# A change to a kernel

A Trainium2 kernel in raw Bass. Each change is traced through the code before it is run; then its result is given, and at the end why.

## The inputs

The reference program's inputs, by name, type and shape:

~~~text
x: float32 [6250, 128]
src: int32 [200000]
dst: int32 [200000]
L0_gnn_kernel: float32 [256, 128]
L0_gnn_bias: float32 [128]
L1_gnn_Wq: float32 [128, 128]
L1_gnn_bq: float32 [128]
L1_gnn_Wk: float32 [128, 128]
L1_gnn_bk: float32 [128]
L1_gnn_Wv: float32 [128, 128]
L1_gnn_bv: float32 [128]
L1_gnn_gamma: float32 [128]
L1_gnn_beta: float32 [128]
~~~

## The kernel

This version passes the check below. Parts that the changes do not touch are left out, as marked.

~~~python
from contextlib import ExitStack
import numpy as np
import concourse.bass as bass
from concourse import mybir
P = 128
FP32 = mybir.dt.float32
BF16 = mybir.dt.bfloat16
FP16 = mybir.dt.float16
I32 = mybir.dt.int32
ALU = mybir.AluOpType
ACT = mybir.ActivationFunctionType
AX = mybir.AxisListType
N_NODES = 6250
N_EDGES = 200000
D = 128
HEADS = 8
HEAD_DIM = D // HEADS
W = D + HEADS
BINS = -(-N_NODES // P)
NODE_SLOTS = BINS * P
LAST_NODES = N_NODES - (BINS - 1) * P
FULL = N_EDGES // P
TAIL = N_EDGES - FULL * P
COLS = FULL + 2
PAD_SRC = (1 << 14) - 1
T = 122
CHUNKS = -(-COLS // T)
BLK = 8
JS = 16
RB = 4
RANK_GROUPS = -(-BINS // RB)
PB = 6
OB = 42
ROWLEN = RB * T
BIG = 32768
tiles_of = lambda k: min(T, COLS - k * T)
pieces = lambda n, m: [(a, min(a + m, n)) for a in range(0, n, m)]
G = 3
slot_tiles = lambda k: -(-(min((k + 1) * T * P, N_EDGES) - k * T * P) // P)
cuts0 = lambda k: slot_tiles(k) + BINS - 1
groups0 = lambda k: -(-cuts0(k) // G)
members = lambda k, g: min(G, cuts0(k) - g * G)
INC = G * groups0(0) + 2
RING0 = 64
OHR = 6
GLOT = 4
GSEMS = 18
ROW = 3 * D + 2
W0 = D + 1
PAIRS = -(-BINS // 2)
LOT = 8
LOTS = -(-BINS // LOT)
TILES = (N_EDGES + BINS * (P - 1)) // P
RUN = T * P
CAPT = -(-(N_EDGES + RUN + P) // P)
LOCAL = P * P + RUN
RUN_LOT = 12
GROUPS = -(-TILES // G)
TT = 13
SLOT_TILES = TT * P
assert GROUPS * G <= SLOT_TILES and slot_tiles(0) + 1 <= P
assert SLOT_TILES - N_EDGES // P <= P
REGS = 24
RING1 = 8
NT = 4
NODE_STEPS = -(-BINS // NT)
class Count:
    def __init__(self, sem):
        self.sem, self.n = sem, 0
    def inc(self, ins, by=1):
        ins.then_inc(self.sem, by)
        self.n += by
        return self.n
def build(nc, x, src, dst, k0, b0, wq, bq, wk, bk, wv, bv, gamma, beta, out):
    def sb(name, shape, dt):
        return nc.sbuf_tensor(name, shape, dt).__enter__()
    def sbp(phase, name, shape, dt):
        return phase.enter_context(nc.sbuf_tensor(name, shape, dt))
    def sem(name):
        return nc.semaphore(name).__enter__()
# ... lines 81 to 88 stand in the diff
    kv_d = dram("kv_table", [NODE_SLOTS, 2 * D], FP32)
    bank = [nc.psum_tensor(f"bank{i}", [P, 512], FP32).__enter__() for i in range(8)]
    ident = sb("ident", [P, P], FP32)
    identb = sb("identb", [P, P], BF16)
    iota1 = sb("iota1", [P, P], FP32)
    stats = sb("stats", [P, BINS, 6], FP32)
    mv = sb("mv", [P, BINS, 2], FP32)
    rstd = sb("rstd", [P, BINS], FP32)
    nbias = sb("nbias", [P, BINS], FP32)
    k0_s = sb("k0_s", [P, 2, D], FP32)
    wn = sb("wn", [P, 3, D], FP32)
    wT = sb("wT", [P, 3, D], FP32)
    acc = sb("acc", [P, BINS, W], FP32)
    placed = ExitStack()
    vT = sbp(placed, "vT", [P, CHUNKS, P], FP32)
    nat_row = sbp(placed, "nat_row", [P, TT], I32)
    sorting = ExitStack()
    bin_b = sbp(sorting, "bin_b", [P, COLS], FP16)
    pcs = sbp(sorting, "pcs", [P, 2, COLS], FP16)
    lb = sbp(sorting, "lb", [P, CHUNKS, BINS + 1], FP32)
    ones_b = sbp(sorting, "ones_b", [P, P], FP16)
    earlier = sbp(sorting, "earlier", [P, P], FP16)
    rank_w = sbp(sorting, "rank_w", [P, P], FP16)
    sel = sbp(sorting, "sel", [2 * RANK_GROUPS, RANK_GROUPS, P], FP16)
    iota_b = sbp(sorting, "iota_b", [P, BINS, OB], FP16)
    iota_l = sbp(sorting, "iota_l", [P, P], FP16)
    tcol = sbp(sorting, "tcol", [P, 1], FP32)
    tcol_less = sbp(sorting, "tcol_less", [P, 1], FP32)
    tcol_b = sbp(sorting, "tcol_b", [P, 1], BF16)
    iota_i = sbp(sorting, "iota_i", [P, INC], FP32)
    iota_256 = sbp(sorting, "iota_256", [P, INC], FP32)
    bin_at = sbp(sorting, "bin_at", [P, BINS], FP32)
    tile_id = sbp(sorting, "tile_id", [P, TT], FP32)
    got = sbp(sorting, "got", [P, RING0, ROW], BF16)
    xs0 = got[:, :, :].rearrange("p a b -> p (a b)")[:, 0:2 * BINS * D].bitcast(FP32)\
        .rearrange("p (n f) -> p n f", f=D)
    s_zero = sem("s_zero")
    s_x = sem("s_x")
    quads = pieces(TT, 4)
    s_nat = [sem(f"s_nat{i}") for i in range(len(quads))]
    zeros = vT[:, :, :].rearrange("p a b -> p (a b)")
    zero_h = zeros[0:2 * RANK_GROUPS, 0:ROWLEN // 2].bitcast(FP16)
    with ExitStack() as phase:
        src_i = sbp(phase, "src_i", [P, COLS], I32)
        dst_e = sbp(phase, "dst_e", [P, COLS], I32)
        tmp_i = sbp(phase, "tmp_i", [P, COLS], I32)
        s_wl = sem("s_wl")
        s_pad = sem("s_pad")
        s_edge = sem("s_edge")
        s_zset = sem("s_zset")
        s_xpad = sem("s_xpad")
        with nc.Block() as block:
            c_pool = Count(sem("s_const"))
            @block.sync
            def _(sp):
                sp.wait_ge(s_pad, 2)
                with nc.allow_non_contiguous_dma("the last edges, one to a partition"):
                    for a, t in ((src, src_i), (dst, dst_e)):
                        sp.dma_start(t[:, 0:FULL], a[0:FULL * P].rearrange("(p c) -> p c", c=FULL))\
                          .then_inc(s_edge, 16)
                        sp.dma_start(t[0:TAIL, FULL:FULL + 1],
                                     a[FULL * P:N_EDGES].rearrange("(p c) -> p c", c=1)).then_inc(s_edge, 16)
                sp.wait_ge(s_xpad, 1)
                head = (BINS - 1) * P
                sp.dma_start(xs0[:, 0:BINS - 1, :],
                             x[0:head, :].rearrange("(n p) f -> p n f", p=P)).then_inc(s_x, 16)
                sp.dma_start(xs0[0:LAST_NODES, BINS - 1, :], x[head:N_NODES, :]).then_inc(s_x, 16)
            @block.scalar
            def _(a):
                for i, w in enumerate((wq, wk, wv)):
                    a.dma_start(wn[:, i, :], w).then_inc(s_wl, 16)
                a.dma_start(k0_s[:, :, :], k0.rearrange("(t p) f -> p t f", p=P)).then_inc(s_wl, 16)
                a.wait_ge(s_wl, 16 * 4)
            @block.gpsimd
            def _(g):
                iota = lambda t, **k: c_pool.inc(g.iota(t, allow_small_or_imprecise_dtypes=True, **k))
                iota(iota_b[:, :, :], pattern=[[1, BINS], [0, OB]], base=0, channel_multiplier=0)
                c_pool.inc(g.memset(earlier[:, :], 1.0))
                c_pool.inc(g.memset(ident[:, :], 0.0))
                c_pool.inc(g.memset(ones_b[:, :], 1.0))
                after(g, c_pool)
                c_pool.inc(g.affine_select(out=ident[:, :], in_=ident[:, :], compare_op=ALU.not_equal,
                                           fill=1.0, base=0, pattern=[[-1, P]], channel_multiplier=1))
                c_pool.inc(g.affine_select(out=earlier[:, :], in_=earlier[:, :], compare_op=ALU.is_gt, fill=0.0,
                                           base=0, pattern=[[1, P]], channel_multiplier=-1))
                g.memset(zeros, 0.0).then_inc(s_zset, 1)
# ... lines 175 to 205 left out
    with ExitStack() as phase:
        table = lambda name, shape, dt: sbp(phase, name, [P] + shape, dt)
        oh = table("oh", [2, BINS, T], FP16)
        cnt_b = table("cnt_b", [BINS], FP16)
        n_of = sbp(phase, "n_of", [BINS, 1], I32)
        nbc_i = sbp(phase, "nbc_i", [BINS, 2], I32)
        nbc = sbp(phase, "nbc", [BINS, 2], FP16)
        lbs = sbp(phase, "lbs", [BINS, CHUNKS], FP32)
        lbs_i = sbp(phase, "lbs_i", [BINS, 1], I32)
        lb2_i = sbp(phase, "lb2_i", [BINS, 2], I32)
# ... lines 216 to 218 left out
        base_i = sbp(phase, "base_i", [BINS, T], I32)
        hl_i = sbp(phase, "hl_i", [BINS, 2, T], I32)
        hl = sbp(phase, "hl", [BINS, 2, 2, T], FP16)
        rows = sbp(phase, "rows", [2 * RANK_GROUPS, 2, RB, T], FP16)
        posg = table("posg", [RANK_GROUPS, T], FP32)
        pos = table("pos", [T], FP32)
        pos_i = table("pos_i", [T], I32)
        dig_i = table("dig_i", [3, T], I32)
        dig = table("dig", [3, T], FP16)
        oh_j = table("oh_j", [JS, T], FP16)
        oh_w = table("oh_w", [BLK, T], FP16)
        pw = table("pw", [2, BLK, T], FP16)
# ... lines 231 to 234 left out
        v_i = table("v_i", [P], I32)
        dst0 = table("dst0", [2, P], I32)
        vt_i = table("vt_i", [P], I32)
        rT = table("rT", [P], BF16)
        te_i = table("te_i", [BINS - 1], I32)
        te = table("te", [BINS - 1], FP32)
        cmp = table("cmp", [2, BINS - 1], FP32)
        cuts = table("cuts", [2], FP32)
        lohi = table("lohi", [2], FP32)
        since = table("since", [INC], FP32)
        pick = table("pick", [INC], BF16)
        binT = table("binT", [BLK, JS], BF16)
        negx = table("negx", [2, INC], FP32)
        slot_f = sbp(phase, "slot_f", [1, INC], I32)
        slot_row = sbp(phase, "slot_row", [1, 2, INC], I32)
        bin0_row = sbp(phase, "bin0_row", [1, 2, INC], I32)
        away = table("away", [2, G, P], BF16)
        oh0 = table("oh0", [OHR, G, P], BF16)
        hn = table("hn", [2, 2, D], FP32)
        hT = table("hT", [2, 2, P], FP32)
        rest = table("rest", [4, 2, D], FP32)
        hk3 = table("hk3", [2 * LOT, ROW], BF16)
        reach = oh[:, :, :, :].rearrange("p a b t -> p (a b t)").bitcast(FP32)[:, 0:TT * BINS]\
            .rearrange("p (n m) -> p n m", m=BINS)
        cum = table("cum", [BINS], FP32)
        nb = table("nb", [BINS], FP32)
        run_row = sbp(phase, "run_row", [1, 2, 2, BINS], I32)
        end_row = sbp(phase, "end_row", [1, BINS], I32)
        tl_i = table("tl_i", [BINS], I32)
        tl = table("tl", [BINS], FP32)
        tend = table("tend", [BINS], FP32)
        step_b = table("step_b", [BINS], FP32)
        ones_t = table("ones_t", [BINS], FP32)
        bt_f = table("bt_f", [TT], FP32)
        bt_i = table("bt_i", [TT], I32)
        moved = table("moved", [TT], FP32)
        s_more = sem("s_more")
        s_num = sem("s_num")
        s_wT = sem("s_wT")
        s_wTr = sem("s_wTr")
        s_var0 = sem("s_var0")
        s_root0 = sem("s_root0")
        s_ln0 = sem("s_ln0")
        s_hn = sem("s_hn")
        s_tr0 = sem("s_tr0")
        s_hT0 = sem("s_hT0")
        s_hk = sem("s_hk")
        s_hi = sem("s_hi")
        s_rest = sem("s_rest")
        s_mid = sem("s_mid")
        s_lo = sem("s_lo")
        s_hkw = sem("s_hkw")
        s_oh = sem("s_oh")
        s_cnt = sem("s_cnt")
        s_cntb = sem("s_cntb")
        s_pre = sem("s_pre")
        s_nb = sem("s_nb")
        s_lb = sem("s_lb")
        s_lbr = sem("s_lbr")
        s_pread = sem("s_pread")
        s_base = sem("s_base")
        s_bw = [sem(f"s_bw{i}") for i in range(2)]
        s_row = [sem(f"s_row{i}") for i in range(2)]
        s_rank = sem("s_rank")
        s_rankr = sem("s_rankr")
        s_val = sem("s_val")
        s_plc = sem("s_plc")
        s_low = sem("s_low")
        s_v = sem("s_v")
        s_dst = sem("s_dst")
        s_vt = sem("s_vt")
        s_vTs = sem("s_vTs")
        s_inc = sem("s_inc")
        s_x0 = sem("s_x0")
        s_rows = sem("s_rows")
        s_away = sem("s_away")
        s_oh0 = sem("s_oh0")
        s_g = [sem(f"s_g{i}") for i in range(GSEMS)]
        s_m0 = sem("s_m0")
        s_a0 = sem("s_a0")
        s_btab = sem("s_btab")
        s_bw2 = sem("s_bw2")
        s_bof = sem("s_bof")
        s_bins = sem("s_bins")
# ... lines 319 to 325 stand in the diff
        steps = [(k, a, b) for k in range(CHUNKS) for a, b in pieces(tiles_of(k), PB)]
        step0 = [sum(len(pieces(tiles_of(i), PB)) for i in range(k)) for k in range(CHUNKS + 1)]
        bins_of = pieces(BINS, RB)
        share = lambda i, n: bins_of[i * RANK_GROUPS // n:(i + 1) * RANK_GROUPS // n] if i < n else []
        group0 = [sum(groups0(i) for i in range(k)) for k in range(CHUNKS + 1)]
        tile0 = [sum(slot_tiles(i) for i in range(k)) for k in range(CHUNKS + 1)]
        added = [sum(cuts0(i) for i in range(k)) + g * G for k in range(CHUNKS) for g in range(groups0(k))]
        lots_of = lambda k: pieces(slot_tiles(k), GLOT)
        lot0 = [sum(len(lots_of(i)) for i in range(k)) for k in range(CHUNKS + 1)]
        lot_size = [b - a for k in range(CHUNKS) for a, b in lots_of(k)]
        arrived = lambda n: 16 * sum(lot_size[n % GSEMS:n + 1:GSEMS])
        last_use = lambda k, t: group0[k] + min((t + BINS - 1) // G, groups0(k) - 1)
        def where(tile):
            k = max(i for i in range(CHUNKS) if tile0[i] <= tile)
            return k, tile - tile0[k]
        step_at = lambda g, n: [i for i in range(n) if 1 + 3 * i // 2 == g]
        stage_at = lambda n, j: 1 + 3 * n // 2 + 2 * j
        turn_groups = lambda k: max(groups0(k - 1) if k else 0,
                                    stage_at(len(pieces(tiles_of(k), PB)), 4) if k < CHUNKS else 0)
        nodes = lambda u: range(2 * u, min(2 * u + 2, BINS))
        first_ranks = [(4 + i, bins_of[a:b]) for i, (a, b) in enumerate(pieces(RANK_GROUPS, 3))]
        NEXT = 4 + len(first_ranks)
        assert NEXT + step0[1] >= PAIRS + 5
        with nc.Block() as block:
            @block.sync
            def _(sp):
                sp.wait_ge(s_zset, 1)
# ... lines 353 to 369 stand in the diff
                    if k >= 2:
                        sp.wait_ge(s_row[k % 2], 16 * (k // 2))
                    sp.dma_start(base_d[k % 2, :, 0:BINS, 0:m].rearrange("l b t -> b l t"), hl[:, k % 2, :, 0:m])\
                      .then_inc(s_bw[k % 2], 16)
                    sp.wait_ge(s_bw[k % 2], 16 * (k // 2 + 1))
                    if k >= 2:
                        sp.wait_ge(s_rank, RANK_GROUPS * (k - 1))
                    sp.dma_start(rows[:, k % 2, :, :].rearrange("q b t -> q (b t)"),
                                 base_d[k % 2, :, :, :].rearrange("l (g b) t -> (l g) (b t)", b=RB))\
                      .then_inc(s_row[k % 2], 16)
                def numbers(row, top):
                    _, regs = nc.values_load_multi_w_load_instructions(
                        row, engines=[mybir.EngineType.SP], min_val=0, max_val=top,
                        skip_runtime_bounds_check_because="counts of at most N_EDGES edges, beside a bin's start")
                    return regs
                def append_runs(k):
# ... lines 386 to 399 stand in the diff
                        begin = numbers(run_row[0:1, k % 2, 0, a:b], RUN)
                        to = numbers(run_row[0:1, k % 2, 1, a:b], (BINS - 1) * CAPT * P + N_EDGES)
# ... lines 402 to 409 stand in the diff
                    if k + 2 < CHUNKS:
                        base_rows(k + 2)
                    append_runs(k)
                sp.wait_ge(s_ends, 1)
                sp.wait_ge(s_cp[(CHUNKS - 1) % 2], 16 * BINS * ((CHUNKS - 1) // 2 + 1))
                for a, b in pieces(BINS, 2 * RUN_LOT):
                    to = numbers(end_row[0:1, a:b], (BINS - 1) * CAPT * P + N_EDGES)
                    for i in range(b - a):
                        sp.dma_start(bins_d[bass.ds(to[i], P)], bins_d[BINS * CAPT * P:BINS * CAPT * P + P])\
                          .then_inc(s_end, 16)
                sp.wait_ge(s_btab, 1)
                with nc.allow_non_contiguous_dma("one tile's bin to a partition"):
                    sp.dma_start(bin_d.rearrange("(c p) -> p c", p=P), bt_i[:, :]).then_inc(s_bw2, 16)
                sp.wait_ge(s_bw2, 16)
            @block.gpsimd
            def _(g):
                c = Count(sem("s_gc"))
                iota = lambda t, **k: c.inc(g.iota(t, allow_small_or_imprecise_dtypes=True, **k))
                c.inc(g.memset(sel[:, :, :], 0.0))
                c.inc(g.memset(hk3[:, :, 3 * D:ROW], 0.0))
                iota(iota_i[:, :], pattern=[[1, INC]], base=0, channel_multiplier=0)
                iota(iota_256[:, :], pattern=[[256, INC]], base=0, channel_multiplier=0)
                after(g, c)
                c.inc(g.affine_select(out=sel[:, :, :], in_=sel[:, :, :], compare_op=ALU.not_equal,
                                      fill=128.0, base=0, pattern=[[-1, RANK_GROUPS], [0, P]],
                                      channel_multiplier=1))
                c.inc(g.memset(hk3[:, :, 3 * D:3 * D + 1], 1.0))
                after(g, c)
                c.inc(g.affine_select(out=sel[:, :, :], in_=sel[:, :, :], compare_op=ALU.not_equal,
                                      fill=1.0, base=-RANK_GROUPS, pattern=[[-1, RANK_GROUPS], [0, P]],
                                      channel_multiplier=1))
                c.inc(g.affine_select(out=rank_w[:, :], in_=earlier[:, :], compare_op=ALU.not_equal,
                                      fill=float(BIG), base=0, pattern=[[-1, P]], channel_multiplier=1))
                c.inc(g.tensor_copy(identb[:, :], ident[:, :]))
                c.inc(g.tensor_copy(tcol_b[:, :], tcol[:, :]))
                iota(bin_at[:, :], pattern=[[CAPT, BINS]], base=0, channel_multiplier=0)
                iota(tile_id[:, :], pattern=[[P, TT]], base=0, channel_multiplier=1)
                after(g, c)
                g.sem_inc(s_more, 1)
                hk_view = hk_d.rearrange("(n p) f -> p n f", p=P)
                for m in range(LOTS):
                    n0, n1 = m * LOT, min((m + 1) * LOT, BINS)
                    g.wait_ge(s_lo, -(-n1 // 2))
                    g.dma_start(hk_view[:, n0:n1, :], hk3[:, m % 2 * LOT:m % 2 * LOT + n1 - n0, :])\
                     .then_inc(s_hkw, 16)
                g.wait_ge(s_hkw, 16 * LOTS)
                for k in range(CHUNKS):
                    g.wait_ge(s_dst, k + 1)
                    for m, (a, b) in enumerate(lots_of(k)):
                        if tile0[k] + b - 1 >= RING0:
                            g.wait_ge(s_m0, last_use(*where(tile0[k] + b - 1 - RING0)) + 1)
                        for t in range(a, b):
# ... lines 462 to 474 stand in the diff
            def _(v):
                c = Count(sem("s_v2"))
                iota_p = bank[3][:, 0:P]
                def one_hot(o, io, numbers):
                    n, m = o.shape[1], o.shape[2]
                    return v.tensor_tensor(out=o, in0=io[:, 0:n, 0:m],
                                           in1=numbers.unsqueeze(1).to_broadcast([P, n, m]), op=ALU.is_equal)
                def bins_one_hot(k, parts=range(3)):
                    lots = pieces(tiles_of(k), OB)
                    if k >= 2 and parts[0] == 0:
                        v.wait_ge(s_rank, RANK_GROUPS * (k - 1))
                    for j in parts:
                        if j < len(lots):
                            a, b = lots[j]
                            o, number = oh[:, k % 2, :, a:b], bin_b[:, k * T + a:k * T + b]
                            if k < 3:
                                ins = one_hot(o, iota_b, number)
                            else:
                                shape = [P, BINS, b - a]
                                ins = v.tensor_tensor(out=o, in0=iota_p[:, 0:BINS].unsqueeze(2).to_broadcast(shape),
                                                      in1=number.unsqueeze(1).to_broadcast(shape), op=ALU.is_equal)
                            if j == len(lots) - 1:
                                ins.then_inc(s_oh, 1)
                def block_counts(k):
                    m = tiles_of(k)
                    v.wait_ge(s_pre, k + 1)
                    c.inc(v.tensor_copy(n_of[:, :], bank[2][0:BINS, m:m + 1]))
                    after(v, c)
                    c.inc(v.tensor_scalar(out=nbc_i[:, 0:1], in0=n_of[:, :], scalar1=P - 1, scalar2=None,
                                          op0=ALU.bitwise_and))
                    c.inc(v.tensor_scalar(out=nbc_i[:, 1:2], in0=n_of[:, :], scalar1=P * P - P, scalar2=None,
                                          op0=ALU.bitwise_and))
                    after(v, c)
                    v.tensor_copy(nbc[:, :], nbc_i[:, :]).then_inc(s_nb, 1)
                def bases(k):
                    m = tiles_of(k)
                    v.wait_ge(s_lb, k + 1)
                    c.inc(v.tensor_copy(lb[:, k, :], bank[2][:, P:P + BINS + 1]))
                    v.tensor_copy(lbs[:, k:k + 1], bank[2][0:BINS, 192:193]).then_inc(s_lbr, 1)
                    v.wait_ge(s_lbr, k + 1)
                    v.tensor_scalar(out=base_i[:, 0:m], in0=bank[2][0:BINS, 0:m], scalar1=lbs[:, k:k + 1],
                                    scalar2=None, op0=ALU.add).then_inc(s_pread, 1)
                    v.wait_ge(s_pread, k + 1)
                    c.inc(v.tensor_scalar(out=hl_i[:, 0, 0:m], in0=base_i[:, 0:m], scalar1=7, scalar2=None,
                                          op0=ALU.arith_shift_right))
                    c.inc(v.tensor_scalar(out=hl_i[:, 1, 0:m], in0=base_i[:, 0:m], scalar1=P - 1, scalar2=None,
                                          op0=ALU.bitwise_and))
                    after(v, c)
                    if k >= 2:
                        v.wait_ge(s_bw[k % 2], 16 * (k // 2))
                    v.tensor_copy(hl[:, k % 2, :, 0:m], hl_i[:, :, 0:m]).then_inc(s_base, 1)
                def ranks(k, lot):
                    m = tiles_of(k)
                    for b0, b1 in lot:
                        r = RANK_GROUPS * k + b0 // RB
                        v.wait_ge(s_rank, r + 1)
                        if b0 == 0:
                            after(v, c)
                        v.tensor_reduce(out=posg[:, b0 // RB, 0:m],
                                        in_=bank[r % 2][:, 0:(b1 - b0) * m].rearrange("p (b t) -> p t b", t=m),
                                        axis=AX.X, op=ALU.max).then_inc(s_rankr, 1)
                def digits(k):
                    m = tiles_of(k)
                    v.wait_ge(s_rankr, RANK_GROUPS * (k + 1))
                    c.inc(v.tensor_reduce(out=pos[:, 0:m], in_=posg[:, :, 0:m].rearrange("p g t -> p t g"),
                                          axis=AX.X, op=ALU.max))
                    after(v, c)
                    if k:
                        v.wait_ge(s_val, 2 * step0[k])
                    c.inc(v.tensor_scalar(out=pos_i[:, 0:m], in0=pos[:, 0:m], scalar1=float(-BIG), scalar2=None,
                                          op0=ALU.add))
                    after(v, c)
                    c.inc(v.tensor_scalar(out=dig_i[:, 0, 0:m], in0=pos_i[:, 0:m], scalar1=7, scalar2=None,
                                          op0=ALU.arith_shift_right))
                    c.inc(v.tensor_scalar(out=dig_i[:, 1, 0:m], in0=pos_i[:, 0:m], scalar1=3, scalar2=JS - 1,
                                          op0=ALU.arith_shift_right, op1=ALU.bitwise_and))
                    c.inc(v.tensor_scalar(out=dig_i[:, 2, 0:m], in0=pos_i[:, 0:m], scalar1=BLK - 1, scalar2=None,
                                          op0=ALU.bitwise_and))
                    after(v, c)
                    c.inc(v.tensor_copy(dig[:, :, 0:m], dig_i[:, :, 0:m]))
# ... lines 555 to 559 left out
                    c.inc(v.tensor_tensor(
                        out=pw[:, :, :, 0:m], in0=oh_w[:, :, 0:m].unsqueeze(1).to_broadcast([P, 2, BLK, m]),
                        in1=pcs[:, :, k * T:k * T + m].unsqueeze(2).to_broadcast([P, 2, BLK, m]), op=ALU.mult))
                    after(v, c)
                def values(q):
# ... lines 565 to 567 left out
                    v.tensor_tensor(out=oh_t[:, q % 2, 0:b - a, :],
                                    in0=iota_p.unsqueeze(1).to_broadcast([P, b - a, P]),
                                    in1=dig[:, 0, a:b].unsqueeze(2).to_broadcast([P, b - a, P]),
                                    op=ALU.is_equal).then_inc(s_val, 1)
                    shape = [P, 2 * BLK, JS, b - a]
                    v.tensor_tensor(
                        out=val[:, q % 2, :, :, 0:b - a],
                        in0=pw[:, :, :, a:b].rearrange("p l w t -> p (l w) t").unsqueeze(2).to_broadcast(shape),
                        in1=oh_j[:, :, a:b].unsqueeze(1).to_broadcast(shape), op=ALU.mult).then_inc(s_val, 1)
# ... lines 577 to 643 left out
                def rows_of_slots(k):
# ... lines 645 to 648 left out
                    c.inc(v.tensor_copy(vt_i[:, :].rearrange("p (w j) -> p w j", j=JS),
                                        vT[:, k, :].rearrange("p (j w) -> p w j", w=BLK)))
# ... lines 651 to 702 left out
                def bin_tables():
# ... lines 704 to 718 left out
                    c.inc(v.tensor_scalar(out=step_b[:, :], in0=tl[:, :], scalar1=-1.0, scalar2=float(CAPT),
# ... lines 720 to 722 left out
                    c.inc(v.tensor_tensor(out=reach[:, :, :], in0=tile_id[:, :].unsqueeze(2).to_broadcast(shape),
                                          in1=tend[:, :].unsqueeze(1).to_broadcast(shape), op=ALU.is_ge))
# ... lines 725 to 728 left out
                    c.inc(v.tensor_tensor(out=reach[:, :, :], in0=reach[:, :, :],
                                          in1=step_b[:, :].unsqueeze(1).to_broadcast(shape), op=ALU.mult))
# ... lines 731 to 815 left out
            def _(t):
# ... lines 817 to 830 left out
                def block_bounds(k):
                    t.wait_ge(s_nb, k + 1)
                    for i in range(2):
                        t.matmul(bank[2][:, P:P + BINS + 1], nbc[:, i:i + 1].to_broadcast([BINS, P]),
# ... lines 835 to 900 left out
                        o = bank[5 + u % 3][:, i * W0:(i + 1) * W0]
                        s = bass.ds(regs[0][(i0 + i) % REGS], 1)
                        row = lambda a, b: got[:, s, a:b].rearrange("p a b -> p (a b)")
                        t.matmul(o, w, row(2 * D, 3 * D + 1), start=True, stop=False)
                        t.matmul(o[:, 0:D], w, row(D, 2 * D), start=False, stop=False)
                        ins = t.matmul(o[:, 0:D], w, row(0, D), start=False, stop=True)
                    ins.then_inc(s_m0, 1)
                def pair(u):
                    if u < PAIRS:
                        t.wait_ge(s_hn, u + 1)
                        if u >= 2:
                            t.wait_ge(s_hT0, u - 1)
                        for i in range(len(nodes(u))):
                            ins = t.transpose(bank[5 + u % 2 * 2][:, i * P:(i + 1) * P], hn[:, u % 2, i, :], ident[:, :])
                        ins.then_inc(s_tr0, 1)
                    if 0 <= u - 1 < PAIRS:
                        t.wait_ge(s_hT0, u)
                        t.wait_ge(s_hi, u - 1)
                        for i in range(len(nodes(u - 1))):
                            ins = t.matmul(bank[6][:, i * D:(i + 1) * D], hT[:, (u - 1) % 2, i, :], k0_s[:, 0, :],
                                           start=True, stop=True)
                        ins.then_inc(s_hk, 1)
                for i in range(3):
                    ins = t.transpose(bank[7][:, i * P:(i + 1) * P], wn[:, i, :], ident[:, :])
                ins.then_inc(s_wT, 1)
                counts(0)
                prefix(0)
                block_bounds(0)
                t.wait_ge(s_wTr, 1)
                for u in range(4):
                    pair(u)
                t.wait_ge(s_more, 1)
                for u, lot in first_ranks:
                    rank(0, lot)
                    pair(u)
                for i in range(step0[1]):
                    place(i)
                    pair(NEXT + i)
                turn(0)
                bins_of_slots(0)
                cut(0)
                counts(1)
                prefix(1)
                block_bounds(1)
                counts(2)
                prefix(2)
                block_bounds(2)
                rank(1, bins_of)
                for k in range(1, CHUNKS + 1):
                    n = len(pieces(tiles_of(k), PB)) if k < CHUNKS else 0
                    for g in range(turn_groups(k)):
                        if g < groups0(k - 1):
                            sums(k - 1, g)
                        for i in step_at(g, n):
                            place(step0[k] + i)
                            if i == 3 and k + 2 < CHUNKS:
                                counts(k + 2)
                            if i == 4 and k + 2 < CHUNKS:
                                prefix(k + 2)
                            if i == 6 and k + 2 < CHUNKS:
                                block_bounds(k + 2)
                            if k + 1 < CHUNKS:
                                rank(k + 1, share(i, n - 1))
                        if n and g == stage_at(n, 0):
                            bins_of_slots(k)
                        if n and g == stage_at(n, 1):
                            turn(k)
                        if n and g == stage_at(n, 2):
                            cut(k)
            @block.scalar
            def _(a):
                def counts_down(k):
                    m = tiles_of(k)
                    a.wait_ge(s_cnt, k + 1)
                    a.wait_ge(s_pre, k)
                    a.activation(cnt_b[0:m, :], bank[2][0:m, 0:BINS], ACT.Copy).then_inc(s_cntb, 1)
                def low_half(k):
                    a.wait_ge(s_plc, step0[k + 1])
                    a.wait_ge(s_v, k)
                    a.activation(low[:, :], bank[4][:, 0:P], ACT.Copy).then_inc(s_low, 1)
# ... lines 981 to 987 stand in the diff
                    u = group0[k] + g
                    if g == 0:
                        a.wait_ge(s_rows, k + 1)
                    if u >= 2:
                        a.wait_ge(s_oh0, u - 1)
                    for i in range(members(k, g)):
                        n = g * G + i
                        ins = a.activation(away[:, u % 2, i, :], iota1[:, :], ACT.Abs, scale=1.0,
                                           bias=negx[:, k % 2, n:n + 1])
                    ins.then_inc(s_away, 1)
                    a.wait_ge(s_away, u + 1)
                    if u >= OHR:
                        a.wait_ge(s_m0, u - OHR + 1)
                    a.activation(oh0[:, u % OHR, :, :], away[:, u % 2, :, :], ACT.Relu, scale=-1.0, bias=1.0)\
                     .then_inc(s_oh0, 1)
                def pair(u):
                    if u < PAIRS:
                        if u >= 2:
                            a.wait_ge(s_tr0, u - 1)
                        for i, n in enumerate(nodes(u)):
                            ins = a.activation(hn[:, u % 2, i, :], xs0[:, n, :], ACT.Relu, scale=rstd[:, n:n + 1],
                                               bias=nbias[:, n:n + 1])
                        ins.then_inc(s_hn, 1)
                    if 0 <= u - 1 < PAIRS:
                        w = u - 1
                        m = len(nodes(w))
                        a.wait_ge(s_tr0, w + 1)
                        if w >= 2:
                            a.wait_ge(s_hk, w - 1)
                        a.activation(hT[:, w % 2, 0:m, :],
                                     bank[5 + w % 2 * 2][:, 0:m * P].rearrange("p (a b) -> p a b", b=P),
                                     ACT.Copy).then_inc(s_hT0, 1)
                    if 0 <= u - 2 < PAIRS:
                        w = u - 2
                        m = len(nodes(w))
                        hk = bank[6][:, 0:m * D].rearrange("p (a b) -> p a b", b=D)
                        a.wait_ge(s_hk, w + 1)
                        if 2 * w % LOT == 0 and 2 * w >= 2 * LOT:
                            a.wait_ge(s_hkw, 16 * (2 * w // LOT - 1))
                        a.activation(acc[:, 2 * w:2 * w + m, 0:D], hk, ACT.Copy, scale=2.0)
                        a.activation(hk3[:, 2 * w % (2 * LOT):2 * w % (2 * LOT) + m, 0:D], hk, ACT.Copy)\
                         .then_inc(s_hi, 1)
                    if 0 <= u - 4 < PAIRS:
                        w = u - 4
                        m = len(nodes(w))
                        a.wait_ge(s_rest, w + 1)
                        a.activation(hk3[:, 2 * w % (2 * LOT):2 * w % (2 * LOT) + m, D:2 * D],
                                     rest[:, w % 4, 0:m, :], ACT.Copy).then_inc(s_mid, 1)
                a.activation(bank[3][:, 0:P], iota_l[:, :], ACT.Copy).then_inc(s_num, 1)
                a.wait_ge(s_wT, 1)
                a.activation(wT[:, :, :], bank[7][:, 0:3 * P].rearrange("p (a b) -> p a b", b=P), ACT.Copy)\
                 .then_inc(s_wTr, 1)
                counts_down(0)
                a.wait_ge(s_var0, 1)
                a.activation(rstd[:, :], rstd[:, :], ACT.Sqrt).then_inc(s_root0, 1)
                a.wait_ge(s_ln0, 1)
                for u in range(NEXT + step0[1]):
                    pair(u)
                low_half(0)
                keep(0)
                counts_down(1)
                counts_down(2)
                for k in range(1, CHUNKS + 1):
                    n = len(pieces(tiles_of(k), PB)) if k < CHUNKS else 0
                    for g in range(turn_groups(k)):
                        if g < groups0(k - 1):
                            hot(k - 1, g)
                        for i in step_at(g, n):
                            if i == 4 and k + 2 < CHUNKS:
                                counts_down(k + 2)
                        if n and g == stage_at(n, 0):
                            low_half(k)
                        if n and g == stage_at(n, 1):
                            keep(k)
    sorting.close()
    xs = sb("xs", [P, BINS, D], FP32)
    hs = sb("hs", [P, BINS, D], FP32)
    b0_s = sb("b0_s", [P, D], FP32)
    bqkv = sb("bqkv", [P, 3, D], FP32)
    gam = sb("gam", [P, D], FP32)
    bet = sb("bet", [P, D], FP32)
    bin_row = sb("bin_row", [1, SLOT_TILES], I32)
# ... lines 1070 to 1073 left out
    with ExitStack() as phase:
# ... lines 1075 to 1101 left out
        with nc.Block() as block:
            @block.vector
            def _(v):
                c = Count(sem("s_v4"))
                def update(k):
# ... lines 1107 to 1117 left out
                    c.inc(v.tensor_tensor(out=upd[:, k % 2, 0:m, :], in0=upd[:, k % 2, 0:m, :],
                                          in1=b0_s[:, :].unsqueeze(1).to_broadcast([P, m, D]), op=ALU.add))
# ... lines 1120 to 1148 left out
                def plus_beta(k):
                    v.wait_ge(s_h1, k + 1)
                    c.inc(v.tensor_tensor(out=xs[:, cut(k), :], in0=xs[:, cut(k), :],
                                          in1=bet[:, :].unsqueeze(1).to_broadcast([P, nt(k), D]), op=ALU.add))
# ... lines 1153 to 1209 left out
            def _(a):
                for t, b in ((b0_s[:, :], b0), (bqkv[:, 0, :], bq), (bqkv[:, 1, :], bk), (bqkv[:, 2, :], bv),
                             (gam[:, :], gamma), (bet[:, :], beta)):
                    a.dma_start(t, b.rearrange("(a n) -> a n", a=1).to_broadcast([P, D])).then_inc(s_wl2, 16)
# ... lines 1214 to 1270 left out
    with ExitStack() as phase:
        nat = vT
        n_i = sbp(phase, "n_i", [P, 4 * P], I32)
        r_i = sbp(phase, "r_i", [P, 4 * P], I32)
        dst_i = sbp(phase, "dst_i", [P, SLOT_TILES], I32)
# ... lines 1276 to 1300 left out
        with nc.Block() as block:
            @block.gpsimd
            def _(g):
                for u in range(GROUPS):
# ... lines 1305 to 1308 left out
                    for i in range(G):
                        t = u * G + i
                        g.indirect_dma_start(out=kv[:, r, i, :], out_offset=None, in_=kv_d,
# ... lines 1312 to 1314 left out
            def _(v):
                c = Count(sem("s_v5"))
                def hot(u):
# ... lines 1318 to 1321 left out
                    v.tensor_tensor(out=oh1[:, u % 4, :, :],
                                    in0=bank[7][:, 0:P].unsqueeze(1).to_broadcast(shape),
                                    in1=r1[:, u * G:u * G + G].unsqueeze(2).to_broadcast(shape),
# ... lines 1325 to 1342 left out
                def weigh(u):
# ... lines 1344 to 1346 left out
                    v.tensor_tensor(out=by_head(wv_s[:, u % 2, :, 0:D]),
                                    in0=by_head(kv[:, u % RING1, :, D:2 * D]),
                                    in1=weight.unsqueeze(3).to_broadcast([P, G, HEADS, HEAD_DIM]),
# ... lines 1350 to 1487 left out
    with ExitStack() as phase:
# ... lines 1489 to 1496 left out
        with nc.Block() as block:
# ... lines 1498 to 1514 left out
            def _(v):
                c = Count(sem("s_v6"))
                def mean(k):
                    m = nt(k)
                    c.inc(v.tensor_tensor(out=by_head(o1[:, cut(k), :]), in0=by_head(acc[:, cut(k), 0:D]),
                                          in1=rw[:, cut(k), :].unsqueeze(3).to_broadcast([P, m, HEADS, HEAD_DIM]),
# ... lines 1521 to 1539 left out
                def finish(k):
                    v.wait_ge(s_z, k + 1)
                    c.inc(v.tensor_tensor(out=o1[:, cut(k), :], in0=o1[:, cut(k), :],
                                          in1=gam[:, :].unsqueeze(1).to_broadcast([P, nt(k), D]), op=ALU.mult))
# ... lines 1544 to 1579 left out
~~~

## The check

Each version is built for the chip and then run in the instruction-level simulator with its race detector on. The run must end, and the outputs must be finite and agree with the reference within bounds. A version can fail by a data race, a semaphore race, a deadlock, NaN or inf, wrong values, a read of memory that it has not written, or a refusal by the build. The simulator fills memory that was never written with NaN and refuses most reads of bytes that still belong to an earlier tile. The race detector takes semaphore waits and drains, with what follows from them, as order. Queue order serves between TensorE's matmuls and transposes, except in the row-tile case below; on another engine it does not order a compute instruction's write after an earlier compute instruction's read, whatever the distance. It also counts as data races, when nothing orders them, two engines on one PSUM bank and 32-partition quadrant, reads included; two matmuls from different row tiles of one tiling mode into one bank and quadrant; and two Pool instructions in which different Q7 cores both read or both write the same 16 partitions, the cores being counted from each operand's start partition. A wait on an engine's compute instruction covers its earlier compute instructions. Most reads of SBUF or PSUM bytes last written under another tensor's name are refused, padding included.

## Change 1, to the kernel above

~~~diff
--- before.py
+++ after.py
@@ -81,8 +81,8 @@
     def after(v, c, n=None):
         v.wait_ge(c.sem, c.n if n is None else n)
     dram = lambda name, shape, dt: nc.dram_tensor(name, shape, dt, kind="Internal").ap()
-    local_d = dram("sorted_chunk", [2, LOCAL], FP32)
-    bins_d = dram("slots_by_bin", [(BINS * CAPT + P) * P], FP32)
+    local_d = dram("sorted_chunk", [2, LOCAL], I32)
+    bins_d = dram("slots_by_bin", [(BINS * CAPT + P) * P], I32)
     base_d = dram("tile_bases", [2, 2, RANK_GROUPS * RB, T], FP16)
     bin_d = dram("bin_of_tile", [SLOT_TILES], I32)
     hk_d = dram("hk_table", [NODE_SLOTS, ROW], BF16)
@@ -319,7 +319,6 @@
         s_runs = sem("s_runs")
         s_loc = [sem(f"s_loc{i}") for i in range(2)]
         s_cp = [sem(f"s_cp{i}") for i in range(2)]
-        s_fill = [sem(f"s_fill{i}") for i in range(2)]
         s_ends = sem("s_ends")
         s_end = sem("s_end")
         s_nrow = sem("s_nrow")
@@ -353,17 +352,9 @@
                 for i in range(2):
                     sp.dma_start(base_d[i, :, :, :].rearrange("l (g b) t -> (l g) (b t)", b=RB), zero_h)\
                       .then_inc(s_zero, 16)
-                for i in range(2):
-                    sp.dma_start(local_d[i, P * P:LOCAL].rearrange("(p c) -> p c", c=P), zeros[0:T, 0:P])\
-                      .then_inc(s_zero, 16)
                 slots_at = bins_d.rearrange("(r c) -> r c", c=P)
-                sp.dma_start(slots_at[BINS * CAPT:BINS * CAPT + P, :], zeros[:, 0:P]).then_inc(s_zero, 16)
-                sp.wait_ge(s_zero, 16 * 5)
-                def fill(j):
-                    a, b = j * RUN, min((j + 1) * RUN, CAPT * P)
-                    sp.dma_start(bins_d[0:BINS * CAPT * P].rearrange("(b c) -> b c", b=BINS)[:, a:b],
-                                 local_d[0:1, P * P:P * P + b - a].to_broadcast([BINS, b - a]))\
-                      .then_inc(s_fill[j % 2], 16)
+                sp.dma_start(slots_at[BINS * CAPT:BINS * CAPT + P, :], zeros[:, 0:P].bitcast(I32)).then_inc(s_zero, 16)
+                sp.wait_ge(s_zero, 16 * 3)
                 def base_rows(k):
                     m = tiles_of(k)
                     sp.wait_ge(s_base, k + 1)
@@ -386,14 +377,11 @@
                     sp.wait_ge(s_vTs, k + 1)
                     if k >= 2:
                         sp.wait_ge(s_cp[k % 2], 16 * BINS * (k // 2))
-                    sp.dma_start(local_d[k % 2, 0:P * P].rearrange("(p c) -> p c", c=P), vT[:, k, :])\
+                    sp.dma_start(local_d[k % 2, 0:P * P].rearrange("(p c) -> p c", c=P),
+                                 vT[:, k, :].bitcast(I32))\
                       .then_inc(s_loc[k % 2], 16)
                     sp.wait_ge(s_loc[k % 2], 16 * (k // 2 + 1))
                     sp.wait_ge(s_runs, k + 1)
-                    for j in (k, k + 1):
-                        sp.wait_ge(s_fill[j % 2], 16 * (j // 2 + 1))
-                    if (k + 2) * RUN < CAPT * P:
-                        fill(k + 2)
                     if k:
                         sp.wait_ge(s_cp[(k - 1) % 2], 16 * BINS * ((k - 1) // 2 + 1))
                     for a, b in pieces(BINS, RUN_LOT):
@@ -402,8 +390,6 @@
                         for i in range(b - a):
                             sp.dma_start(bins_d[bass.ds(to[i], RUN)], local_d[k % 2, bass.ds(begin[i], RUN)])\
                               .then_inc(s_cp[k % 2], 16)
-                fill(0)
-                fill(1)
                 base_rows(0)
                 base_rows(1)
                 for k in range(CHUNKS):
@@ -462,13 +448,14 @@
                             g.indirect_dma_start(out=got[:, (tile0[k] + t) % RING0, :], out_offset=None, in_=hk_d,
                                                  in_offset=bass.IndirectOffsetOnAxis(dst0[:, k % 2, t:t + 1], 0))\
                              .then_inc(s_g[(lot0[k] + m) % GSEMS], 16)
-                g.wait_ge(s_zero, 16 * 5)
+                g.wait_ge(s_zero, 16 * 3)
                 g.wait_ge(s_nrow, 1)
                 g.wait_ge(s_end, 16 * BINS)
                 g.wait_ge(s_inc, CHUNKS)
                 for i, (a, b) in enumerate(quads):
                     for j in range(a, b):
-                        g.indirect_dma_start(out=vT[:, j, :], out_offset=None, in_=bins_d.rearrange("(r c) -> r c", c=P),
+                        g.indirect_dma_start(out=vT[:, j, :].bitcast(I32), out_offset=None,
+                                             in_=bins_d.rearrange("(r c) -> r c", c=P),
                                              in_offset=bass.IndirectOffsetOnAxis(nat_row[:, j:j + 1], 0))\
                          .then_inc(s_nat[i], 16)
             @block.vector
@@ -981,7 +968,7 @@
                 def keep(k):
                     a.wait_ge(s_vt, k + 1)
                     if k == 0:
-                        a.wait_ge(s_zero, 16 * 5)
+                        a.wait_ge(s_zero, 16 * 3)
                     a.activation(vT[:, k, :].rearrange("p (j w) -> p w j", w=BLK),
                                  bank[2][:, 256:256 + P].rearrange("p (w j) -> p w j", j=JS), ACT.Copy).then_inc(s_vTs, 1)
                 def hot(k, g):
~~~

### Trace

1. Hunks in order.
 - `local_d` and `bins_d` go from FP32 to I32, both 4 bytes.
 - `s_fill` disappears.
 - The two zero writes to the tail of `local_d`, the function `fill` and the SP wait for five `s_zero` DMAs go. The write of the P zero rows at `BINS * CAPT` stays, through `bitcast(I32)`, and the wait becomes `16 * 3`.
 - In `append_runs` the store from `vT` is bitcast, and the `s_fill` waits and `fill(k + 2)` go.
 - `fill(0)` and `fill(1)` go.
 - GpSimd waits for `16 * 3`, and the final gather writes `vT[:, j, :].bitcast(I32)`.
 - ACT `keep(0)` waits for `16 * 3`.

2. `s_zero` count. The increments left are two DMAs to `base_d[i]` and one to `slots_at`, each 16, so 48. The waits on SP, GpSimd and ACT all ask for 48, which only three complete DMAs reach. No printed line still asks for 80.

3. Does `keep(0)` overwrite zeros that are still being read? `zero_h` covers 26 partitions and 244 fp32 columns of `vT` (chunk 0 and most of chunk 1). The row zeros cover columns 0 to 127. All three reads complete before 48. `keep(1)` comes after `keep(0)` on ACT, whose wait has already passed. Closed by `a.wait_ge(s_zero, 16 * 3)`.

4. Sizes. BINS = 49, T = 122, RUN = 15616, COLS = 1564, CHUNKS = 13. CAPT = ceil(215744 / 128) = 1686. LOCAL = 16384 + 15616 = 32000. A copy reads `local_d[k % 2, begin : begin + RUN]`, with `begin` up to 15616, so it ends at 31232 at most, inside 32000.

5. Does a copy read bytes never written? Only elements 0 to 16383 of each half are written now. With `begin` above 768 the copy reaches the tail. That is certain for most bins in chunk 0, so unwritten DRAM is copied into `bins_d`. The memory holds the simulator's filler, not another tensor's bytes. The operands on both sides are I32, a type in which no element is a NaN, and a DMA copy moves the bits. Whether those bits matter depends on where they end up.

6. Where does the filler land? A real entry of the chunk lies below RUN in the sorted order, so it is below 16384 and was written by `vT[:, k, :]`. For bin b, chunk k's copy puts the bin's own run first, then other entries and possibly filler. Chunk k + 1 begins at the end of the bin's real run and overwrites RUN elements from there. A bin's end advances by at most 15616 per chunk, so every real position receives a real value in its own chunk. Later copies start after it.

7. The last chunk. Behind a bin's final end, filler or foreign entries may remain. The `end_row` DMAs then write P zeros from `to[i]`. The last partial tile of a bin has at most 127 positions after the end, all within those 128 zeros. The old fill contributed nothing inside that range, since the copies had already overwritten it.

8. Could the gather pick a row beyond a bin's last tile? `nat_row` is computed in lines partly left out. The printed part adds `step_b`, built from `-tl + CAPT`, for each bin with `tile_id >= tend`. For a tile within bin b this gives b * CAPT plus its index in the bin. For a surplus tile all 49 steps apply, giving 49 * 1686 + (tile_id - total). SLOT_TILES is 1664 and the total is at least about 1562, so the offset is at most 101, below the 128 zero rows. The assert `SLOT_TILES - N_EDGES // P <= P` agrees. No selected row should hold filler.

9. Are the copies still ordered without `s_fill`? Chunk k waits for `s_cp[(k-1)%2]` at `16 * BINS * ((k-1)//2 + 1)`. At k = 1 this is 784 on semaphore 0; at k = 6, 3 * 784 on semaphore 1; at k = 12, 6 * 784 on semaphore 1. Each is a full count. Chunk k + 1 of the same parity is not issued before, so no increment of a later chunk can fill it. Within one chunk bins are disjoint: a target starts at most 200000 after the bin's base, and with RUN that is 215616, below 215808.

10. Overwriting `local_d`. At k = 2 the store waits for `s_cp[0]` at 784, all the copies out of half 0. Fill used to read half 0's tail only, and that read is gone too. `s_loc` orders the store before the copies. Reads of the tail have no writer to race with.

11. The end DMAs. SP waits for `s_cp[0]` at 16 * 49 * 7, after having waited for chunk 11. It also passed `s_zero` at 48 before, so the source rows exist. The gather on GpSimd waits for `s_end` at 16 * 49 and for `s_zero`, covering both kinds of zero. The Trainium skill's DMA page says that the full increment means the data landed.

12. Does the new type cause a conversion? The skill's DMA page allows a cast only on SWDGE, so the SP DMAs need equal types. Zero rows: I32 to I32. Store: I32 view of `vT` to I32. Copies: I32 both. Gather: I32 to an I32 view of `vT`, bits kept. Later readers of `nat = vT` see the same fp32 patterns, and integer zero is 0.0. Every bitcast keeps 4 bytes, so the shapes match.

13. Do removed waits make a deadlock or starve anyone? They only remove conditions on SP; `fill` signalled nobody else in printed lines. `base_rows(0)` simply starts sooner, behind `s_zero` and `s_base`.

14. Weighing. Semaphore counts, types and ordering close. The riskiest access is the copy out of the unwritten tail of `local_d`. It moves as I32, and the later copies plus the `s_end` zeros keep it out of every gathered row. What remains is the possibility that the simulator refuses an unwritten integer read as such. That would be a certain failure at chunk 0, but the stated NaN filler points away from it. The forecast is a pass.

Verdict before the run: it passes the check (chance of passing: 81 in 100).

### Result

The version read memory that it had not written, or went out of bounds.

~~~text
RuntimeError: Attempt to read data for DRAM tensor sorted_chunk accessed memory that's partially uninitialized
~~~

## Trying a fix

Step 14 raised this refusal, on the read that step 5 found. `sorted_chunk` is `local_d`: only elements 0 to 16383 of each half are written, and a copy from `begin` above 768 reads further. The removed tail writes caused it, so both return as I32.

~~~diff
--- before.py
+++ after.py
@@ -353,7 +353,10 @@
                     sp.dma_start(base_d[i, :, :, :].rearrange("l (g b) t -> (l g) (b t)", b=RB), zero_h)\
                       .then_inc(s_zero, 16)
+                for i in range(2):
+                    sp.dma_start(local_d[i, P * P:LOCAL].rearrange("(p c) -> p c", c=P),
+                                 zeros[0:T, 0:P].bitcast(I32)).then_inc(s_zero, 16)
                 slots_at = bins_d.rearrange("(r c) -> r c", c=P)
                 sp.dma_start(slots_at[BINS * CAPT:BINS * CAPT + P, :], zeros[:, 0:P].bitcast(I32)).then_inc(s_zero, 16)
-                sp.wait_ge(s_zero, 16 * 3)
+                sp.wait_ge(s_zero, 16 * 5)
                 def base_rows(k):
                     m = tiles_of(k)
@@ -449,5 +452,5 @@
                                                  in_offset=bass.IndirectOffsetOnAxis(dst0[:, k % 2, t:t + 1], 0))\
                              .then_inc(s_g[(lot0[k] + m) % GSEMS], 16)
-                g.wait_ge(s_zero, 16 * 3)
+                g.wait_ge(s_zero, 16 * 5)
                 g.wait_ge(s_nrow, 1)
                 g.wait_ge(s_end, 16 * BINS)
@@ -969,5 +972,5 @@
                     a.wait_ge(s_vt, k + 1)
                     if k == 0:
-                        a.wait_ge(s_zero, 16 * 3)
+                        a.wait_ge(s_zero, 16 * 5)
                     a.activation(vT[:, k, :].rearrange("p (j w) -> p w j", w=BLK),
                                  bank[2][:, 256:256 + P].rearrange("p (w j) -> p w j", j=JS), ACT.Copy).then_inc(s_vTs, 1)
~~~

Each tail holds 15616 elements, exactly 122 rows of 128, so both halves become fully written before any copy. Five DMAs give 80, the count that all three waits ask for, and `keep(0)` stays behind the reads of `vT`. The remaining risk is `bins_d`, which has gaps without `fill`: the gathered rows should all be written, but a check over the whole table would refuse it. A pass is the likelier end. Chance of passing: 80 in 100.

The patched version passed the check.

The run confirms that writing both tails and waiting for `16 * 5` cures the unwritten read; the patched version was not run on a chip. The run did not refuse the gather out of `bins_d`, so the forecast's remaining risk did not come about. The removal of the two tail writes is given up, and `keep(0)` waits for two more DMAs; `fill` stays out and the I32 types stay. No run tested the three waits apart. The words "both halves become fully written before any copy" go too far: the tails are, but elements 0 to 16383 of half 1 are stored only in chunk 1, after chunk 0's copies. What holds is that each half is fully written before its own copies.

## Why change 1 failed

The deciding rule is the check's own: a DMA copy like this one may not read DRAM that was never written, whatever its type. Before the change the two tail writes, awaited at `16 * 5` on SP, protected every copy.

By the printed code only the checker objects (not run on a chip): later copies and the end zeros should keep stray tail values out of every gathered row, though part of the row arithmetic is not printed.

The trace in hindsight. Step 5 found the faulty access, "With `begin` above 768 the copy reaches the tail", and called it certain. It was then excused because the types are I32 and no element is a NaN. Step 14 named a refusal as a possibility and dismissed it: "the stated NaN filler points away from it". That assumed that unwritten memory is caught only through the value of its filler. The check lists a read of unwritten memory as a failure of its own, apart from NaN, and it applies at the copy, whatever later happens to the bytes.

Steps 6 to 8 answer whether the filler reaches a gathered row. That bears on the result's values, not on whether the read is allowed. Recounting the numbers of the failing version (48 for `s_zero`, CAPT = 1686, waits of 784, 3 * 784 and 6 * 784) finds no error. The patched version also runs without `fill` and `s_fill`, which supports their removal.

To carry over. When a change drops the initial fill of a DRAM scratch tensor, compare the written extent with the full length of every fixed-size copy at a runtime offset. Under this check the unwritten read itself fails, even if the type is integer and the copied bytes are later overwritten.
